# A change to a kernel

A Trainium2 kernel in raw Bass. Each change is traced through the code before it is run; then its result is given, and at the end why.

## The inputs

From the reference program:

~~~python
kernel_name = 'mk_seq_preln_d1_jaxref_r8_5037b3'
~~~

The reference program's inputs, by name, type and shape:

~~~text
L0_attn_x: float32 [8, 512, 128]
L0_attn_norm_w: float32 [128]
L0_attn_Wq: float32 [128, 128]
L0_attn_Wk: float32 [128, 128]
L0_attn_Wv: float32 [128, 128]
L0_attn_Wqf: float32 [8, 16]
L0_attn_Wkf: float32 [8, 16]
L0_attn_Wout: float32 [256, 128]
L0_ffn_gate_W: float32 [128, 8]
L0_ffn_mlp_W1: float32 [4, 128, 512]
L0_ffn_mlp_b1: float32 [4, 512]
L0_ffn_mlp_W2: float32 [4, 512, 128]
L0_ffn_mlp_b2: float32 [4, 128]
L0_ffn_kan_ln_g0: float32 [4, 128]
L0_ffn_kan_ln_b0: float32 [4, 128]
L0_ffn_kan_sl_W0: float32 [4, 1024, 256]
L0_ffn_kan_sl_b0: float32 [4, 256]
L0_ffn_kan_ln_g1: float32 [4, 256]
L0_ffn_kan_ln_b1: float32 [4, 256]
L0_ffn_kan_sl_W1: float32 [4, 2048, 128]
L0_ffn_kan_sl_b1: float32 [4, 128]
~~~

## The kernel

This version passes the check below. Parts that the changes do not touch are left out, as marked.

~~~python
from contextlib import ExitStack
import concourse.bass as bass
from concourse import mybir
ALU = mybir.AluOpType
ACT = mybir.ActivationFunctionType
AX = mybir.AxisListType
F32 = mybir.dt.float32
F16 = mybir.dt.float16
BF16 = mybir.dt.bfloat16
I32 = mybir.dt.int32
P = 128
B, T, D = 8, 512, 128
H, DH, FEAT = 16, 8, 16
NT = T // P
WIN = 64
WQ = P + WIN
HG = 4
NHG = H // HG
LN_EPS, RMS_EPS, LIN_EPS = 1e-5, 1e-6, 1e-6
NEG = -1e30
E, E2 = 8, 4
# ... lines 22 to 27 stand in the diff
GRID_LO, GRID_HI = -1.2, 0.2
KR = 3 * DH
SHIFT_ROW = KR
# ... lines 31 to 57 left out
SLOTS = 3
# ... lines 59 to 69 left out
def transformer_kernel(nc, x, norm_w, Wq, Wk, Wv, Wqf, Wkf, Wout, gate_W, mW1, mb1, mW2, mb2,
                       g0, b0, kW0, kb0, g1, b1, kW1, kb1, grid, out):
    with ExitStack() as ctx:
        def sb(name, shape, dt=F32):
            return ctx.enter_context(nc.sbuf_tensor(name, shape, dt))
        def sem(name):
            return ctx.enter_context(nc.semaphore(name))
        identf = sb("identf", [P, P])
# ... lines 78 to 99 left out
        stack = [[sb(f"stack{s}{u}", [P, H * T], F16) for s in range(3)] for u in range(2)]
# ... lines 101 to 103 left out
        stats2c = sb("stats2c", [P, 1])
# ... lines 105 to 114 left out
        Pb = sb("Pb", [P, 2, 5120])
# ... lines 116 to 136 left out
        cnt_i = sb("cnt_i", [1, E], I32)
        n_i = sb("n_i", [1, 2], I32)
        kp_raw = sb("kp_raw", [P, E2, 6])
        kp_all = sb("kp_all", [P, E2, 27])
        grid_sb = sb("grid_sb", [P, G])
        pad_rec = Pb[:, 0, 0:2 * E * TOK // P].bitcast(I32)
# ... lines 143 to 165 stand in the diff
        h2_d = nc.dram_tensor("h2_d", [TOK + TS, D], F32, kind="Internal").ap()
        n2_d = nc.dram_tensor("n2_d", [TOK + TS, D], F32, kind="Internal").ap()
        acc_d = nc.dram_tensor("acc_d", [TOK + TS, D], F32, kind="Internal").ap()
        slot_d = nc.dram_tensor("slot_d", [E * TOK, 2], I32, kind="Internal").ap()
        kp_d = nc.dram_tensor("kp_d", [E2, P, 27], F32, kind="Internal").ap()
        kb_d = nc.dram_tensor("kb_d", [E2, F2 + D], F32, kind="Internal").ap()
# ... lines 172 to 216 left out
        slots_done = sem("slots_done")
        pads_ready = sem("pads_ready")
        pads_stored = sem("pads_stored")
# ... lines 220 to 236 stand in the diff
        out_rows, h2_rows, n2_rows = (a[0:TOK].rearrange("(b t p) d -> b p t d", b=B, p=P)
                                      for a in (acc_d, h2_d, n2_d))
        def slot(job):
            return ring[:, job % SLOTS]
        def fill_no(job, i):
            return i * USES + (job // SLOTS + 1)
        def wait_filled(eng, job, i):
            eng.wait_ge(filled[job % SLOTS], fill_no(job, i))
        def wait_freed(eng, job, i):
            if job >= SLOTS or not isinstance(i, int):
                eng.wait_ge(freed[job % SLOTS], i * USES + job // SLOTS)
# ... lines 248 to 251 left out
        def batch_no(i, u, per, off):
            return i * (2 * per) + (u * per + off)
        def load_counts(eng):
# ... lines 255 to 260 stand in the diff
        PAD_DMAS = 16 * 6
        blk = ctx.enter_context(nc.Block())
        @blk.sync
        def _(sp):
            sp.sem_inc(mrow_loaded, LEAD_DMA)
            sp.sem_inc(rows_stored, LEAD_DMA)
# ... lines 267 to 282 left out
            sp.dma_start(kb_raw[:, :, 0:F2], kb0.unsqueeze(0)).then_inc(kp_loaded, 16)
            sp.dma_start(kb_raw[:, :, F2:], kb1.unsqueeze(0)).then_inc(kp_loaded, 16)
            sp.dma_start(grid_sb[:], grid.unsqueeze(0).to_broadcast([P, G])).then_inc(kp_loaded, 16)
# ... lines 286 to 311 left out
            with sp.Fori(0, B // 2) as i:
                for s, n, k, u in SCHED:
# ... lines 314 to 325 left out
                    if s == "logit":
                        rows = bass.ds(b, 1)
# ... lines 328 to 339 left out
            n_kind = load_counts(sp)
            def tile_slots(kind, k):
                per = E2 * TOK // TS
                at = sp.value_load(tab_i[0:1, kind, 0, bass.ds(k, 1)], min_val=kind * per, max_val=kind * per + per - 1)
                e = sp.value_load(tab_i[0:1, kind, 1, bass.ds(k, 1)], min_val=kind * E2, max_val=kind * E2 + E2 - 1)
                return bass.ds(e - kind * E2, 1), slot_d.rearrange("(n p q) w -> n p q w", p=P, q=Q4)[bass.ds(at, 1)].rearrange(
                    "a p q w -> (a p) q w")
# ... lines 347 to 378 stand in the diff
        @blk.gpsimd
        def _(pool):
            count = [0]
            def link(ins, i=0, per=0):
                count[0] += 1
                ins.then_inc(pool_chain, 1)
                pool.wait_ge(pool_chain, i * per + count[0])
            pool.sem_inc(slots_done, LEAD)
# ... lines 387 to 412 left out
            half, ln_eps, rms_eps, minus, one = (consts[:, k, :] for k in range(5))
# ... lines 414 to 444 left out
            last = pool.memset(carry[:, 0:1], 0.0)
            last.then_inc(pads_ready, 1)
# ... lines 447 to 449 left out
            with pool.Fori(0, B // 2) as i:
                for s, n, k, u in SCHED:
                    b = i * 2 + u
                    if s == "lin":
                        for cp in range(2):
                            pool.wait_ge(dm_ready, batch_no(i, u, 8, 2 * n + cp + 1))
                            pd = Pb[:, n % 2, 1024 * cp:1024 * (cp + 1)]
                            pool.tensor_tensor(pd, pd, pd, ALU.mult).then_inc(pd_ready, 1)
# ... lines 458 to 462 left out
                    if s == "total":
                        pool.wait_ge(rec_ready, batch_no(i, u, 1, 1))
                        pool.sem_inc(pool_at, 1)
                        for t in range(NT):
                            for c in range(2):
                                pool.indirect_dma_start(
                                    slot_d, bass.IndirectOffsetOnAxis(ap=pos[:, t, c:c + 1], axis=0),
                                    rec[:, t, c, :], None).then_inc(slots_stored, 16)
                        pool.wait_ge(slots_stored, batch_no(i, u, 128, 128))
                        pool.sem_inc(slots_done, 1)
            assert count[0] - start == POOL_PER, count[0] - start
# ... lines 474 to 527 stand in the diff
            act.sem_inc(pw_ready, LEAD)
            act.sem_inc(y_out[1], LEAD)
            act.wait_ge(prep_mm, 1)
            act.activation(w_T[:], slot(0)[:, 0, 0:D], ACT.Copy).then_inc(act_prep, 1)
            act.wait_ge(prep_mm, 2)
            act.activation(w_u[:], slot(1)[:, 0, 0:D], ACT.Copy).then_inc(act_prep, 1)
            def front(s, bf, u, job, i):
                wait_filled(act, job, i)
                src = slot(job)
                if s == "hT":
                    act.activation(hT[:], src[:, 0, :], ACT.Copy).then_inc(freed[job % SLOTS], 1)
                if s in SPLIT:
                    if s == "q" and not isinstance(bf, int):
                        act.wait_ge(hl_stored, bf * 32)
                    act.activation(hi[:, SPLIT.index(s), :], src[:, 0, :], ACT.Copy).then_inc(hi_ready, 1)
                if s == "v":
                    act.activation(vaug[:, u, :, :, 0:DH], src[:, 0, :].rearrange(
                        "p (t h d) -> p t h d", t=NT, h=H), ACT.Copy).then_inc(freed[job % SLOTS], 1)
# ... lines 546 to 548 left out
            with act.Fori(0, B // 2) as i:
                for s, n, k, u in SCHED:
# ... lines 551 to 553 left out
                    if s == "mT":
# ... lines 555 to 557 left out
                        act.activation(mT16[:], slot(job)[0:H, 0, :], ACT.Copy).then_inc(mT_ready, 1)
                        act.wait_ge(mT_ready, batch_no(i, u, 1, 1))
                        act.sem_inc(freed[job % SLOTS], 1)
                    if s == "lin":
                        for j in range(HG):
# ... lines 563 to 566 left out
                            act.activation(Pb[:, n % 2, 2048 + 768 * j:2048 + 768 * (j + 1)].rearrange(
                                "p (k q) -> p k q", k=2), slot(job)[:, :, 0:384], ACT.Square,
                                bias=1.0).then_inc(freed[job % SLOTS], 1)
                    if s == "win":
                        for c in range(NT):
# ... lines 572 to 582 left out
                            act.sem_inc(freed[job % SLOTS], 1)
# ... lines 584 to 587 left out
                    if s in ("ycT", "h2T"):
                        job = JOBS[(s, n, 0, u)]
                        wait_filled(act, job, i)
                        if s == "ycT":
                            act.activation(ycT[:], slot(job)[:], ACT.Copy).then_inc(freed[job % SLOTS], 1)
                        else:
                            act.activation(h2T[:], slot(job)[:, 0, :], ACT.Copy).then_inc(freed[job % SLOTS], 1)
                    if s == "rank":
# ... lines 596 to 629 stand in the diff
            def link(ins, i=0, per=0):
                count[0] += 1
                ins.then_inc(dve_chain, 1)
                dve.wait_ge(dve_chain, i * per + count[0])
            dve.sem_inc(y_out[0], LEAD)
# ... lines 635 to 639 left out
            dve.memset(pv[:], 0.0).then_inc(const_ready, 1)
# ... lines 641 to 647 left out
            dve.tensor_scalar(w_n[:, 3, :], w_raw[:, 0, :], nw[:], None, ALU.mult).then_inc(prep_dve, 1)
            dve.wait_ge(prep_mm, 1)
            dve.tensor_tensor(m_blk[:], slot(0)[:, 1, 0:P], block[:], ALU.mult).then_inc(prep_dve, 1)
# ... lines 651 to 663 left out
            def normed(bf, u):
                dve.wait_ge(coef_ready, bf + 1)
                for t in range(NT):
                    last = dve.tensor_scalar(hn[:, t, :], xb[:, t, :], c1[:, 2, t:t + 1],
# ... lines 668 to 849 left out
            for kind in range(2):
# ... lines 851 to 860 left out
                link2(dve.tensor_scalar(tab_f[:, 6, kind], tab_f[:, 4, kind], float((kind + 1) * E2 * TOK // TS - 1),
                                        None, ALU.min))
                link2(dve.tensor_copy(tab_i[:, kind, 0], tab_f[:, 6, kind]))
                link2(dve.tensor_scalar(tab_i[:, kind, 1], tab_i[:, kind, 0], (TOK // TS).bit_length() - 1, None,
                                        ALU.logical_shift_right))
                link2(dve.tensor_copy(n_i[:, kind:kind + 1], tab_e[:, 4, E2 * kind + 3:E2 * kind + 4]))
# ... lines 867 to 917 stand in the diff
            pe.wait_ge(const_ready, 3)
            pe.wait_ge(prep_dve, 1)
            pe.transpose(slot(0)[:, 0, 0:P], w_n[:, 3, :], identf[:])
# ... lines 921 to 924 left out
            pe.matmul(slot(1)[:, 0, 0:D], w_T[:], m_blk[:], start=True, stop=True).then_inc(prep_mm, 1)
            pe.wait_ge(act_prep, 2)
            def front(s, bf, u, job, i, first):
# ... lines 928 to 933 left out
                dst = slot(job)
                if s == "hT":
                    for t in range(NT):
                        mm = pe.transpose(dst[:, 0, P * t:P * (t + 1)], hn[:, t, :], identf[:])
                if s in SPLIT:
                    w = {"q": w_n[:, 0, :], "k": w_n[:, 1, :], "u": w_u[:]}[s]
                    mm = pe.matmul(dst[:, 0, :], w, hT[:], start=True, stop=True)
                if s == "v":
                    for t in range(NT):
                        mm = pe.matmul(dst[:, 0, P * t:P * (t + 1)], hT[:, P * t:P * (t + 1)], w_n[:, 2, :],
                                       start=True, stop=True)
                mm.then_inc(filled[job % SLOTS], 1)
# ... lines 946 to 948 left out
            with pe.Fori(0, B // 2) as i:
                for s, n, k, u in SCHED:
# ... lines 951 to 1066 left out
                    if s == "out":
# ... lines 1068 to 1071 left out
                        for t in range(NT):
                            for kind in range(2):
                                mm = pe.matmul(slot(job)[:, 0, P * t:P * (t + 1)], ycT[:, kind, P * t:P * (t + 1)],
                                               wout[:, kind, :], start=(kind == 0), stop=(kind == 1))
                        mm.then_inc(filled[job % SLOTS], 1)
                    if s == "h2T":
# ... lines 1078 to 1080 left out
                        for t in range(NT):
                            mm = pe.transpose(slot(job)[:, 0, P * t:P * (t + 1)], h2[:, t, :], identf[:])
                        mm.then_inc(filled[job % SLOTS], 1)
                    if s == "logit":
# ... lines 1085 to 1088 left out
                        for t in range(NT):
                            mm = pe.matmul(slot(job)[:, 0, 8 * t:8 * (t + 1)], h2T[:, P * t:P * (t + 1)], gate[:],
                                           start=True, stop=True)
                        mm.then_inc(filled[job % SLOTS], 1)
                    if s == "rank":
# ... lines 1094 to 1096 left out
                        for t in range(NT):
                            for t2 in range(t + 1):
                                mm = pe.matmul(slot(job)[:, 0, E * t:E * (t + 1)], upper[:] if t2 == t else ones_bf[:],
                                               sel[:, t2, :], start=(t2 == 0), stop=(t2 == t))
                        mm.then_inc(filled[job % SLOTS], 1)
                    if s == "total":
                        job = JOBS[(s, n, 0, u)]
                        wait_freed(pe, job, i)
                        for t in range(NT):
                            mm = pe.matmul(slot(job)[:, 0, 0:E], ones_bf[:], sel[:, t, :], start=(t == 0),
# ... lines 1107 to 1180 stand in the diff
    from concourse.bass_utils import run_bass_kernel_spmd as run
    nc = bacc.Bacc("TRN2", target_bir_lowering=False, num_devices=1)
    names = ["L0_attn_x", "L0_attn_norm_w", "L0_attn_Wq", "L0_attn_Wk", "L0_attn_Wv", "L0_attn_Wqf",
# ... lines 1184 to 1190 left out
        args.append(nc.dram_tensor(name, a.shape, mybir.dt.from_np(a.dtype), kind="ExternalInput").ap())
# ... lines 1192 to 1196 left out
~~~

## The check

Each version is built for the chip and then run in the instruction-level simulator with its race detector on. The run must end, and the outputs must be finite and agree with the reference within bounds. A version can fail by a data race, a semaphore race, a deadlock, NaN or inf, wrong values, a read of memory that it has not written, or a refusal by the build. The simulator fills memory that was never written with NaN and refuses most reads of bytes that still belong to an earlier tile.

## Change 1, to the kernel above

~~~diff
--- before.py
+++ after.py
@@ -22,6 +22,8 @@
 F, F2, G = 512, 256, 8
 TS = 512
 Q4 = TS // P
+SIGS = 4
+STEPS = (G, 2 * G)
 RECS = 4
 TOK = B * T
 TILES = 20
@@ -143,23 +145,28 @@
         zero_rows = Pb[:, 0, 512:512 + TS * D // P]
         kb_raw = Pb[0:1, 0, 1024:1024 + E2 * (F2 + D)].rearrange("p (e n) -> p e n", e=E2)
         ones1 = sb("ones1", [1, P])
-        kprm = sb("kprm", [P, 2, 27])
-        kbias = sb("kbias", [1, 2, F2 + D])
-        mprm = sb("mprm", [P, 2, F // P])
+        kprm = sb("kprm", [P, RECS, 27])
+        mprm = sb("mprm", [P, RECS, F // P])
         mbias = sb("mbias", [1, 2, D])
-        trec = sb("trec", [P, RECS, Q4, 2], I32)
+        trec = sb("trec", [P, 2, RECS, Q4, 2], I32)
         zst = sb("zst", [P, Q4, 6])
         zmv = sb("zmv", [P, Q4, 2])
         zc = sb("zc", [P, 6, Q4])
         kconst = sb("kconst", [P, 3, Q4])
-        area = [[stack[u][m][:].bitcast(F32) for m in range(3)] for u in range(2)]
-        wbuf = [area[0][0], area[0][1]]
-        sig = area[0][2].rearrange("p (r n) -> p r n", r=8)
-        bas = area[1][0].rearrange("p (r n) -> p r n", r=8)
-        zn = area[1][1][:, 0:Q4 * F2].rearrange("p (q f) -> p q f", q=Q4)
-        xg = area[1][1][:, 1024:2048].rearrange("p (a q d) -> p a q d", a=2, q=Q4)
-        ysb = area[1][1][:, 2048:3072].rearrange("p (a q d) -> p a q d", a=2, q=Q4)
-        mxs = area[1][1][:, 3072:3584]
+        space = [stack[u][m][:].bitcast(F32) for u in range(2) for m in range(3)]
+        space += [Pb[:, 0, 0:4096], Pb[:, 1, 0:4096]]
+        kbias = [Pb[0:1, r // 2, 4096 + (F2 + D) * (r % 2):4096 + (F2 + D) * (r % 2 + 1)] for r in range(RECS)]
+        kw = [space[0], space[1]]
+        basis = [space[2 + z].rearrange("p (r n) -> p r n", r=G) for z in range(2)]
+        sig = [space[4][:, 2048 * z:2048 * (z + 1)].rearrange("p (r n) -> p r n", r=SIGS) for z in range(2)]
+        k_rows, m_rows = (space[5][:, 2048 * z:2048 * z + 1024].rearrange("p (a q d) -> p a q d", a=2, q=Q4)
+                          for z in range(2))
+        k_res, m_res = (space[5][:, 2048 * z + 1024:2048 * (z + 1)].rearrange("p (a q d) -> p a q d", a=2, q=Q4)
+                        for z in range(2))
+        zn = space[6][:, 0:Q4 * F2].rearrange("p (q f) -> p q f", q=Q4)
+        mw = [space[6][:, 1024 * (1 + z):1024 * (2 + z)] for z in range(2)]
+        mxs = space[6][:, 3072:3072 + TS]
+        gelu = space[7].rearrange("p (r n) -> p r n", r=2 * (F // P))
         ring = ctx.enter_context(nc.psum_tensor("ring", [P, SLOTS, 2, 512], F32))
         pv = ctx.enter_context(nc.psum_tensor("pv", [P, 2, 512], F32))
         hl_d = nc.dram_tensor("hl_d", [2, P, 3, T], F16, kind="Internal").ap()
@@ -220,17 +227,16 @@
         kp_loaded = sem("kp_loaded")
         kp_ready = sem("kp_ready")
         table_ready = sem("table_ready")
-        k_w, k_x, m_w, m_x = ([sem(f"{name}{u}") for u in range(2)] for name in ("k_w", "k_x", "m_w", "m_x"))
-        k_rec, m_rec = ([sem(f"{name}{u}") for u in range(RECS)] for name in ("k_rec", "m_rec"))
-        k_added, m_added = sem("k_added"), sem("m_added")
-        k_xT, k_sig, k_bas, k_mm = sem("k_xT"), sem("k_sig"), sem("k_bas"), sem("k_mm")
-        k_st, k_cf, k_zn, k_hT, k_y, k_add = (sem("k_st"), sem("k_cf"), sem("k_zn"), sem("k_hT"),
-                                             sem("k_y"), sem("k_add"))
+        k_w0, k_w1, k_x, m_w1, m_w2, m_x = ([sem(f"{name}_{u}") for u in range(2)] for name in (
+            "k_w0", "k_w1", "k_x", "m_w1", "m_w2", "m_x"))
+        k_rec, m_rec = ([sem(f"{name}_{u}") for u in range(RECS)] for name in ("k_rec", "m_rec"))
+        k_xT, k_hT, k_st2, k_st, k_cf, k_zn, k_y, k_add, k_added = (
+            sem(name) for name in ("k_xT", "k_hT", "k_st2", "k_st", "k_cf", "k_zn", "k_y", "k_add", "k_added"))
+        k_sig, k_bas, k_mm = ([sem(f"{name}{z}") for z in range(2)] for name in ("k_sig", "k_bas", "k_mm"))
+        m_xT, m_xs, m_h, m_g, m_mm, m_y, m_add, m_added = (
+            sem(name) for name in ("m_xT", "m_xs", "m_h", "m_g", "m_mm", "m_y", "m_add", "m_added"))
         pool_at = sem("pool_at")
-        kan_start = sem("kan_start")
-        m_xT, m_xs, m_h, m_g, m_mm, m_y, m_add = (sem("m_xT"), sem("m_xs"), sem("m_h"), sem("m_g"),
-                                                  sem("m_mm"), sem("m_y"), sem("m_add"))
-        k_st2 = sem("k_st2")
+        mlps_done = sem("mlps_done")
         all_added = sem("all_added")
         copied = sem("copied")
         x_rows = x.rearrange("b (t p) d -> b p t d", p=P)
@@ -255,6 +261,12 @@
             eng.wait_ge(table_ready, 1)
             return [eng.value_load(n_i[0:1, kind:kind + 1], min_val=0, max_val=TILES) for kind in range(2)]
         LEAD, LEAD_DMA = 1, 16
+        TILE_LEAD = 4
+        def tile_no(k, per=1, part=None, back=0):
+            return k * per + ((TILE_LEAD - back) * per + (per if part is None else part))
+        def tile_lead(eng, *sems):
+            for s_, per in sems:
+                eng.sem_inc(s_, TILE_LEAD * per)
         def use_no(buffers, i, u, per):
             return i * (RECS // buffers * per) + (u // buffers + 1) * per
         W_DMAS = 10
@@ -347,32 +359,37 @@
             with sp.Fori(0, TILES // RECS) as i:
                 for u in range(RECS):
                     k = i * RECS + u
+                    w = mw[u % 2]
                     with sp.If(k < n_kind[0]):
                         e, rows = tile_slots(0, k)
-                        sp.wait_ge(m_added, k)
-                        sp.dma_start(trec[:, u], rows).then_inc(m_rec[u % RECS], 16)
-                        sp.wait_ge(m_y, k)
-                        sp.dma_start(wbuf[u % 2][:, 0:F], mW1[e].rearrange("a p n -> (a p) n")).then_inc(m_w[u % 2], 16)
-                        sp.dma_start(wbuf[u % 2][:, F:2 * F].rearrange("p (f n) -> p f n", f=F // P),
-                                     mW2[e].rearrange("a (f p) n -> (a p) f n", p=P)).then_inc(m_w[u % 2], 16)
+                        sp.wait_ge(m_added, tile_no(k, back=RECS))
+                        sp.dma_start(trec[:, 0, u], rows).then_inc(m_rec[u], 16)
+                        sp.wait_ge(m_g, tile_no(k, F // P, back=2))
+                        sp.dma_start(w[:, 0:F], mW1[e].rearrange("a p n -> (a p) n")).then_inc(m_w1[u % 2], 16)
                         with nc.allow_non_contiguous_dma(reason="512 words"):
-                            sp.dma_start(mprm[:, u % 2], mb1[e].rearrange("a (f p) -> (a p) f", p=P)).then_inc(m_w[u % 2], 16)
-                        sp.dma_start(mbias[:, u % 2], mb2[e]).then_inc(m_w[u % 2], 16)
-            sp.wait_ge(kan_start, 1)
+                            sp.dma_start(mprm[:, u], mb1[e].rearrange("a (f p) -> (a p) f", p=P)
+                                         ).then_inc(m_w1[u % 2], 16)
+                        sp.wait_ge(m_y, tile_no(k, back=2))
+                        sp.dma_start(w[:, F:2 * F].rearrange("p (f n) -> p f n", f=F // P),
+                                     mW2[e].rearrange("a (f p) n -> (a p) f n", p=P)).then_inc(m_w2[u % 2], 16)
+                        sp.dma_start(mbias[:, u % 2], mb2[e]).then_inc(m_w2[u % 2], 16)
             with sp.Fori(0, TILES // RECS) as i:
                 for u in range(RECS):
                     k = i * RECS + u
+                    w = kw[u % 2]
                     with sp.If(k < n_kind[1]):
                         e, rows = tile_slots(1, k)
-                        sp.wait_ge(k_added, k)
-                        sp.dma_start(trec[:, u], rows).then_inc(k_rec[u % RECS], 16)
-                        sp.wait_ge(k_y, k)
-                        sp.dma_start(wbuf[u % 2][:, 0:2048].rearrange("p (g n) -> p g n", g=G),
-                                     kW0[e].rearrange("a (p g) n -> (a p) g n", g=G)).then_inc(k_w[u % 2], 16)
-                        sp.dma_start(wbuf[u % 2][:, 2048:4096].rearrange("p (f x) -> p f x", f=2),
-                                     kW1[e].rearrange("a (f p g) n -> (a p) f (g n)", f=2, g=G)).then_inc(k_w[u % 2], 16)
-                        sp.dma_start(kprm[:, u % 2], kp_d[e].rearrange("a p c -> (a p) c")).then_inc(k_w[u % 2], 16)
-                        sp.dma_start(kbias[:, u % 2], kb_d[e]).then_inc(k_w[u % 2], 16)
+                        sp.wait_ge(k_added, tile_no(k, back=RECS))
+                        sp.dma_start(trec[:, 1, u], rows).then_inc(k_rec[u], 16)
+                        sp.wait_ge(k_zn, tile_no(k, back=2))
+                        sp.dma_start(w[:, 0:2048].rearrange("p (g n) -> p g n", g=G),
+                                     kW0[e].rearrange("a (p g) n -> (a p) g n", g=G)).then_inc(k_w0[u % 2], 16)
+                        sp.dma_start(kprm[:, u], kp_d[e].rearrange("a p c -> (a p) c")).then_inc(k_w0[u % 2], 16)
+                        sp.dma_start(kbias[u], kb_d[e]).then_inc(k_w0[u % 2], 16)
+                        sp.wait_ge(k_y, tile_no(k, back=2))
+                        sp.dma_start(w[:, 2048:4096].rearrange("p (f x) -> p f x", f=2),
+                                     kW1[e].rearrange("a (f p g) n -> (a p) f (g n)", f=2, g=G)
+                                     ).then_inc(k_w1[u % 2], 16)
             sp.wait_ge(all_added, 1)
             sp.dma_start(out.rearrange("b t d -> (b t) d"), acc_d[0:TOK]).then_inc(copied, 16)
             sp.wait_ge(copied, 16)
@@ -474,54 +491,62 @@
             n_kind = load_counts(pool)
             pool.wait_ge(rows_stored, LEAD_DMA + 48 * B)
             pool.wait_ge(pads_stored, PAD_DMAS)
-            pool.sem_inc(m_added, 2)
-            def gather(rows, i, u, rec_sem, xT_sem, x_sem):
+            tile_lead(pool, (m_added, 1), (k_added, 1), (k_cf, 6))
+            def gather(kind, i, u):
+                source, rec_sem, xT_sem, x_sem, dst = ((h2_d, m_rec, m_xT, m_x, m_rows),
+                                                       (n2_d, k_rec, k_xT, k_x, k_rows))[kind]
                 pool.wait_ge(rec_sem[u % RECS], use_no(RECS, i, u, 16))
-                pool.wait_ge(xT_sem, i * RECS + u)
+                pool.wait_ge(xT_sem, tile_no(i * RECS + u, back=2))
                 pool.sem_inc(pool_at, 1)
                 for q in range(Q4):
-                    pool.indirect_dma_start(xg[:, u % 2, q, :], None, rows, bass.IndirectOffsetOnAxis(
-                        ap=trec[:, u % RECS, q, 0:1], axis=0)).then_inc(x_sem[u % 2], 16)
-            def scatter_add(i, u, y_sem, add_sem, added):
-                k = i * RECS + u
-                pool.wait_ge(y_sem, k + 2)
-                pool.wait_ge(add_sem, k * 64)
+                    pool.indirect_dma_start(dst[:, u % 2, q, :], None, source, bass.IndirectOffsetOnAxis(
+                        ap=trec[:, kind, u % RECS, q, 0:1], axis=0)).then_inc(x_sem[u % 2], 16)
+            def scatter_add(kind, i, u):
+                y_sem, add_sem, added, src = ((m_y, m_add, m_added, m_res), (k_y, k_add, k_added, k_res))[kind]
+                k = i * RECS + u
+                pool.wait_ge(y_sem, tile_no(k))
+                pool.sem_inc(pool_at, 1)
+                for q in range(Q4):
+                    pool.indirect_dma_start(acc_d, bass.IndirectOffsetOnAxis(ap=trec[:, kind, u, q, 0:1], axis=0),
+                                            src[:, u % 2, q, :], None, compute_op=ALU.add).then_inc(add_sem, 16)
+                pool.wait_ge(add_sem, k * 64 + 64)
                 pool.sem_inc(added, 1)
-                for q in range(Q4):
-                    pool.indirect_dma_start(acc_d, bass.IndirectOffsetOnAxis(ap=trec[:, u, q, 0:1], axis=0),
-                                            ysb[:, u % 2, q, :], None, compute_op=ALU.add).then_inc(add_sem, 16)
-            with pool.If(n_kind[0] > 0):
-                gather(h2_d, 0, 0, m_rec, m_xT, m_x)
+            def hidden_coefficients(i, u):
+                k = i * RECS + u
+                pool.wait_ge(k_st, tile_no(k))
+                for c, (a, b_, op) in enumerate((
+                        (zmv[:, :, 1], kconst[:, 0, :], ALU.mult), (zc[:, 0, :], kconst[:, 2, :], ALU.add),
+                        (zc[:, 1, :], half, ALU.pow), (zc[:, 2, :], kconst[:, 1, :], ALU.mult),
+                        (zmv[:, :, 0], zc[:, 3, :], ALU.mult), (zc[:, 4, :], minus, ALU.mult))):
+                    pool.tensor_tensor(zc[:, c, :], a, b_, op).then_inc(k_cf, 1)
+                    if c < 5:
+                        pool.wait_ge(k_cf, tile_no(k, 6, c + 1))
+            for u in range(2):
+                with pool.If(n_kind[0] > u):
+                    gather(0, 0, u)
             with pool.Fori(0, TILES // RECS) as i:
                 for u in range(RECS):
                     k = i * RECS + u
-                    with pool.If(k + 1 < n_kind[0]):
-                        gather(h2_d, i, u + 1, m_rec, m_xT, m_x)
+                    with pool.If(k + 2 < n_kind[0]):
+                        gather(0, i, u + 2)
                     with pool.If(k < n_kind[0]):
-                        scatter_add(i, u, m_y, m_add, m_added)
-            pool.wait_ge(m_add, n_kind[0] * 64)
-            pool.sem_inc(kan_start, 1)
-            pool.sem_inc(k_added, 2)
+                        scatter_add(0, i, u)
+            for u in range(2):
+                with pool.If(n_kind[1] > u):
+                    gather(1, 0, u)
             with pool.If(n_kind[1] > 0):
-                gather(n2_d, 0, 0, k_rec, k_xT, k_x)
+                hidden_coefficients(0, 0)
+            with pool.If(n_kind[1] > 2):
+                gather(1, 0, 2)
             with pool.Fori(0, TILES // RECS) as i:
                 for u in range(RECS):
                     k = i * RECS + u
                     with pool.If(k + 1 < n_kind[1]):
-                        gather(n2_d, i, u + 1, k_rec, k_xT, k_x)
+                        hidden_coefficients(i, u + 1)
+                    with pool.If(k + 3 < n_kind[1]):
+                        gather(1, i, u + 3)
                     with pool.If(k < n_kind[1]):
-                        pool.wait_ge(k_st, k + 1)
-                        for c, (a, b_, op) in enumerate((
-                                (zmv[:, :, 1], kconst[:, 0, :], ALU.mult),
-                                (zc[:, 0, :], kconst[:, 2, :], ALU.add),
-                                (zc[:, 1, :], half, ALU.pow),
-                                (zc[:, 2, :], kconst[:, 1, :], ALU.mult),
-                                (zmv[:, :, 0], zc[:, 3, :], ALU.mult),
-                                (zc[:, 4, :], minus, ALU.mult))):
-                            pool.tensor_tensor(zc[:, c, :], a, b_, op).then_inc(k_cf, 1)
-                            pool.wait_ge(k_cf, k * 6 + c + 1)
-                        scatter_add(i, u, k_y, k_add, k_added)
-            pool.wait_ge(k_add, n_kind[1] * 64)
+                        scatter_add(1, i, u)
             pool.sem_inc(all_added, 1)
         @blk.scalar
         def _(act):
@@ -596,34 +621,59 @@
                         act.wait_ge(gap_ready, batch_no(i, u, 1, 1))
                         act.activation(sc[:, 7, :], sc[:, 6, :], ACT.Exp).then_inc(exp_ready, 1)
             n_kind = load_counts(act)
+            tile_lead(act, (m_xs, 1), (m_g, F // P), (k_sig[0], G), (k_sig[1], 2 * G))
+            def copy_rows(i, u):
+                k = i * RECS + u
+                act.wait_ge(m_xT, tile_no(k))
+                act.wait_ge(m_h, tile_no(k, F // P, back=1))
+                act.activation(mxs, pv[:, 0, :], ACT.Copy).then_inc(m_xs, 1)
+            def hidden(i, u):
+                k = i * RECS + u
+                act.wait_ge(m_w1[u % 2], use_no(2, i, u, 32))
+                act.wait_ge(m_mm, tile_no(k, back=2))
+                for f in range(F // P):
+                    act.wait_ge(m_h, tile_no(k, F // P, f + 1))
+                    act.activation(gelu[:, 4 * (u % 2) + f, :], ring[:, f // 2, f % 2, :], ACT.Gelu,
+                                   bias=mprm[:, u % RECS, f:f + 1]).then_inc(m_g, 1)
+            with act.If(n_kind[0] > 0):
+                copy_rows(0, 0)
+                hidden(0, 0)
+            with act.If(n_kind[0] > 1):
+                copy_rows(0, 1)
             with act.Fori(0, TILES // RECS) as i:
                 for u in range(RECS):
                     k = i * RECS + u
-                    with act.If(k < n_kind[0]):
-                        act.wait_ge(m_w[u % 2], use_no(2, i, u, 64))
-                        act.wait_ge(m_xT, k + 2)
-                        act.activation(mxs, pv[:, 0, :], ACT.Copy).then_inc(m_xs, 1)
-                        act.wait_ge(m_mm, k)
-                        for f in range(F // P):
-                            act.wait_ge(m_h, k * 4 + f + 1)
-                            act.activation(bas[:, f, :], ring[:, f // 2, f % 2, :], ACT.Gelu,
-                                           bias=mprm[:, u % 2, f:f + 1]).then_inc(m_g, 1)
+                    with act.If(k + 1 < n_kind[0]):
+                        hidden(i, u + 1)
+                    with act.If(k + 2 < n_kind[0]):
+                        copy_rows(i, u + 2)
+            def sigmoids(z, i, u):
+                k = i * RECS + u
+                if z == 0:
+                    act.wait_ge(k_w0[u % 2], use_no(2, i, u, 48))
+                    act.wait_ge(k_xT, tile_no(k))
+                else:
+                    act.wait_ge(k_hT, tile_no(k))
+                for g in range(STEPS[z]):
+                    f = g // G
+                    act.wait_ge(k_bas[z], tile_no(k, STEPS[z], g + 1 - SIGS))
+                    prm = kprm[:, u % RECS]
+                    if z == 0:
+                        src, scale, bias = pv[:, 0, :], prm[:, 0:1], prm[:, 1 + g:2 + g]
+                    else:
+                        src, scale, bias = ring[:, 1, f, :], prm[:, 9 + f:10 + f], prm[:, 11 + g:12 + g]
+                    act.activation(sig[z][:, g % SIGS, :], src, ACT.Sigmoid, bias=bias, scale=scale
+                                   ).then_inc(k_sig[z], 1)
+            for u in range(2):
+                with act.If(n_kind[1] > u):
+                    sigmoids(0, 0, u)
             with act.Fori(0, TILES // RECS) as i:
                 for u in range(RECS):
                     k = i * RECS + u
                     with act.If(k < n_kind[1]):
-                        act.wait_ge(k_w[u % 2], use_no(2, i, u, 64))
-                        for g in range(3 * G):
-                            if g == 0:
-                                act.wait_ge(k_xT, k + 2)
-                            if g == G:
-                                act.wait_ge(k_hT, k + 1)
-                            act.wait_ge(k_bas, k * 24 + g + 1)
-                            src = pv[:, 0, :] if g < G else ring[:, 1, g // G - 1, :]
-                            scale = kprm[:, u % 2, 0:1] if g < G else kprm[:, u % 2, 8 + g // G:9 + g // G]
-                            bias = kprm[:, u % 2, 1 + g:2 + g] if g < G else kprm[:, u % 2, 3 + g:4 + g]
-                            act.activation(sig[:, g % 8, :], src, ACT.Sigmoid, bias=bias, scale=scale
-                                           ).then_inc(k_sig, 1)
+                        sigmoids(1, i, u)
+                    with act.If(k + 2 < n_kind[1]):
+                        sigmoids(0, i, u + 2)
         @blk.vector
         def _(dve):
             count = [0]
@@ -867,51 +917,76 @@
             dve.wait_ge(slots_done, LEAD + B)
             dve.sem_inc(table_ready, 1)
             n_kind = load_counts(dve)
-            dve.sem_inc(m_y, 1)
-            dve.sem_inc(k_y, 1)
-            dve.sem_inc(k_bas, 8)
+            tile_lead(dve, (m_y, 1), (k_y, 1), (k_st2, 1), (k_st, 1), (k_zn, 1), (k_bas[0], G), (k_bas[1], 2 * G))
             weight = trec[:].bitcast(F32)
-            def weighted(u, factor, done):
+            def weighted(kind, i, u):
+                k = i * RECS + u
+                rec_sem, added, mm_sem, per, dst, y_sem = (
+                    (m_rec, m_added, m_mm, 1, m_res, m_y), (k_rec, k_added, k_mm[1], 2 * G, k_res, k_y))[kind]
+                dve.wait_ge(rec_sem[u], use_no(RECS, i, u, 16))
+                dve.wait_ge(added, tile_no(k, back=2))
+                dve.wait_ge(mm_sem, tile_no(k, per))
                 for q in range(Q4):
-                    last = dve.tensor_scalar(ysb[:, u % 2, q, :], pv[:, 1, P * q:P * (q + 1)], weight[:, u, q, 1:2],
-                                             factor, ALU.mult, ALU.mult)
-                last.then_inc(done, 1)
+                    last = dve.tensor_scalar(dst[:, u % 2, q, :], pv[:, 1, P * q:P * (q + 1)],
+                                             weight[:, kind, u, q, 1:2], (1.0, -4.0)[kind], ALU.mult, ALU.mult)
+                last.then_inc(y_sem, 1)
+            def basis_functions(z, i, u, steps):
+                k = i * RECS + u
+                for g in steps:
+                    dve.wait_ge(k_sig[z], tile_no(k, STEPS[z], g + 1))
+                    dve.wait_ge(k_mm[z], tile_no(k, STEPS[z], g + 1 - G))
+                    s_ = sig[z][:, g % SIGS, :]
+                    dve.scalar_tensor_tensor(basis[z][:, g % G, :], s_, -1.0, s_, ALU.add, ALU.mult
+                                             ).then_inc(k_bas[z], 1)
+            def z_rows(q):
+                return ring[:, 0, q // 2, F2 * (q % 2):F2 * (q % 2 + 1)]
+            def hidden_stats(i, u):
+                k = i * RECS + u
+                dve.wait_ge(k_mm[0], tile_no(k, G))
+                for q in range(Q4):
+                    last = dve.bn_stats(zst[:, q, :], z_rows(q))
+                last.then_inc(k_st2, 1)
+                dve.wait_ge(k_st2, tile_no(k))
+                dve.tensor_copy(stats2c[:], zst[:, 0, 0:1])
+                for q in range(Q4):
+                    last = dve.bn_aggr(zmv[:, q, :], zst[:, q, :])
+                last.then_inc(k_st, 1)
+            def hidden_norm(i, u):
+                k = i * RECS + u
+                dve.wait_ge(k_cf, tile_no(k, 6))
+                dve.wait_ge(k_hT, tile_no(k, back=1))
+                for q in range(Q4):
+                    last = dve.tensor_scalar(zn[:, q, :], z_rows(q), zc[:, 3, q:q + 1], zc[:, 5, q:q + 1],
+                                             ALU.mult, ALU.add)
+                last.then_inc(k_zn, 1)
             with dve.Fori(0, TILES // RECS) as i:
                 for u in range(RECS):
                     k = i * RECS + u
                     with dve.If(k < n_kind[0]):
-                        dve.wait_ge(m_rec[u % RECS], use_no(RECS, i, u, 16))
-                        dve.wait_ge(m_added, k + 2)
-                        dve.wait_ge(m_mm, k + 1)
-                        weighted(u, 1.0, m_y)
+                        weighted(0, i, u)
+            with dve.If(n_kind[1] > 0):
+                basis_functions(0, 0, 0, range(G))
+                hidden_stats(0, 0)
+                hidden_norm(0, 0)
+            with dve.If(n_kind[1] > 1):
+                basis_functions(0, 0, 1, range(G))
             with dve.Fori(0, TILES // RECS) as i:
                 for u in range(RECS):
                     k = i * RECS + u
                     with dve.If(k < n_kind[1]):
-                        for g in range(3 * G):
-                            if g == G:
-                                dve.wait_ge(k_mm, k * 24 + G + 8)
-                                for q in range(Q4):
-                                    last = dve.bn_stats(zst[:, q, :], ring[:, 0, q // 2, F2 * (q % 2):F2 * (q % 2 + 1)])
-                                last.then_inc(k_st2, 1)
-                                dve.wait_ge(k_st2, k + 1)
-                                dve.tensor_copy(stats2c[:], zst[:, 0, 0:1])
-                                for q in range(Q4):
-                                    last = dve.bn_aggr(zmv[:, q, :], zst[:, q, :])
-                                last.then_inc(k_st, 1)
-                                dve.wait_ge(k_cf, k * 6 + 6)
-                                for q in range(Q4):
-                                    last = dve.tensor_scalar(zn[:, q, :], ring[:, 0, q // 2, F2 * (q % 2):F2 * (q % 2 + 1)],
-                                                             zc[:, 3, q:q + 1], zc[:, 5, q:q + 1], ALU.mult, ALU.add)
-                                last.then_inc(k_zn, 1)
-                            dve.wait_ge(k_sig, k * 24 + g + 1)
-                            dve.wait_ge(k_mm, k * 24 + g + 1)
-                            dve.scalar_tensor_tensor(bas[:, g % 8, :], sig[:, g % 8, :], -1.0, sig[:, g % 8, :],
-                                                     ALU.add, ALU.mult).then_inc(k_bas, 1)
-                        dve.wait_ge(k_rec[u % RECS], use_no(RECS, i, u, 16))
-                        dve.wait_ge(k_added, k + 2)
-                        dve.wait_ge(k_mm, k * 24 + 24 + 8)
-                        weighted(u, -4.0, k_y)
+                        basis_functions(1, i, u, range(0, G))
+                    with dve.If(k + 1 < n_kind[1]):
+                        hidden_stats(i, u + 1)
+                    with dve.If(k < n_kind[1]):
+                        basis_functions(1, i, u, range(G, G + 2))
+                    with dve.If(k + 1 < n_kind[1]):
+                        hidden_norm(i, u + 1)
+                    with dve.If(k < n_kind[1]):
+                        basis_functions(1, i, u, range(G + 2, 2 * G))
+                    with dve.If(k + 2 < n_kind[1]):
+                        basis_functions(0, i, u + 2, range(G))
+                    with dve.If(k < n_kind[1]):
+                        weighted(1, i, u)
         @blk.tensor
         def _(pe):
             pe.sem_inc(pv_done, LEAD)
@@ -1107,74 +1182,103 @@
                                            stop=(t == NT - 1))
                         mm.then_inc(filled[job % SLOTS], 1)
             n_kind = load_counts(pe)
-            pe.sem_inc(m_xT, 1)
-            pe.sem_inc(k_xT, 1)
-            def rows_transposed(u):
+            tile_lead(pe, (m_xT, 1), (m_h, F // P), (m_mm, 1), (k_xT, 1), (k_hT, 1), (k_mm[0], G), (k_mm[1], 2 * G))
+            def rows_transposed(kind, i, u):
+                k = i * RECS + u
+                x_sem, rows, xT_sem = ((m_x, m_rows, m_xT), (k_x, k_rows, k_xT))[kind]
+                pe.wait_ge(x_sem[u % 2], use_no(2, i, u, 64))
+                pe.wait_ge(*((m_xs, tile_no(k, back=1)) if kind == 0 else (k_sig[0], tile_no(k, G, back=1))))
                 for q in range(Q4):
-                    mm = pe.transpose(pv[:, 0, P * q:P * (q + 1)], xg[:, u % 2, q, :], identf[:])
-                return mm
+                    mm = pe.transpose(pv[:, 0, P * q:P * (q + 1)], rows[:, u % 2, q, :], identf[:])
+                mm.then_inc(xT_sem, 1)
+            def bias_row(dst, copies, row, n):
+                pe.matmul(dst.rearrange("p (q d) -> p q d", q=copies), ones1[:],
+                          row.unsqueeze(1).to_broadcast([1, copies, n]), start=True, stop=True)
+            def mlp_first(i, u):
+                k = i * RECS + u
+                pe.wait_ge(m_w1[u % 2], use_no(2, i, u, 32))
+                pe.wait_ge(m_xs, tile_no(k))
+                pe.wait_ge(m_g, tile_no(k, F // P, back=1))
+                for f in range(F // P):
+                    pe.matmul(ring[:, f // 2, f % 2, :], mw[u % 2][:, P * f:P * (f + 1)], mxs,
+                              start=True, stop=True).then_inc(m_h, 1)
+            def mlp_second(i, u):
+                k = i * RECS + u
+                pe.wait_ge(m_w2[u % 2], use_no(2, i, u, 32))
+                pe.wait_ge(m_y, tile_no(k, back=1))
+                bias_row(pv[:, 1, :], Q4, mbias[:, u % 2], D)
+                for f in range(F // P):
+                    pe.wait_ge(m_g, tile_no(k, F // P, f + 1))
+                    for q in range(Q4):
+                        mm = pe.matmul(pv[:, 1, P * q:P * (q + 1)], gelu[:, 4 * (u % 2) + f, P * q:P * (q + 1)],
+                                       mw[u % 2][:, F + D * f:F + D * (f + 1)], start=False, stop=True,
+                                       skip_group_check=True)
+                mm.then_inc(m_mm, 1)
+            with pe.If(n_kind[0] > 0):
+                rows_transposed(0, 0, 0)
+                mlp_first(0, 0)
+            with pe.If(n_kind[0] > 1):
+                rows_transposed(0, 0, 1)
             with pe.Fori(0, TILES // RECS) as i:
                 for u in range(RECS):
                     k = i * RECS + u
+                    with pe.If(k + 1 < n_kind[0]):
+                        mlp_first(i, u + 1)
+                    with pe.If(k + 2 < n_kind[0]):
+                        rows_transposed(0, i, u + 2)
                     with pe.If(k < n_kind[0]):
-                        pe.wait_ge(m_x[u % 2], use_no(2, i, u, 64))
-                        pe.wait_ge(m_xs, k)
-                        rows_transposed(u % 2).then_inc(m_xT, 1)
-                        pe.wait_ge(m_w[u % 2], use_no(2, i, u, 64))
-                        pe.wait_ge(m_g, k * 4)
-                        pe.wait_ge(m_xs, k + 1)
-                        for f in range(F // P):
-                            pe.matmul(ring[:, f // 2, f % 2, :], wbuf[u % 2][:, P * f:P * (f + 1)], mxs,
-                                      start=True, stop=True).then_inc(m_h, 1)
-                        pe.wait_ge(m_y, k + 1)
-                        pe.matmul(pv[:, 1, :].rearrange("p (q d) -> p q d", q=Q4), ones1[:],
-                                  mbias[:, u % 2].unsqueeze(1).to_broadcast([1, Q4, D]), start=True, stop=True)
-                        for f in range(F // P):
-                            pe.wait_ge(m_g, k * 4 + f + 1)
-                            for q in range(Q4):
-                                mm = pe.matmul(pv[:, 1, P * q:P * (q + 1)], bas[:, f, P * q:P * (q + 1)],
-                                               wbuf[u % 2][:, F + D * f:F + D * (f + 1)], start=False, stop=True,
-                                               skip_group_check=True)
-                        mm.then_inc(m_mm, 1)
-            pe.wait_ge(m_y, n_kind[0] + 1)
-            pe.sem_inc(k_mm, 8)
+                        mlp_second(i, u)
+            pe.wait_ge(m_y, n_kind[0] + TILE_LEAD)
+            pe.sem_inc(mlps_done, 1)
+            def kan_first(i, u):
+                k = i * RECS + u
+                pe.wait_ge(k_w0[u % 2], use_no(2, i, u, 48))
+                pe.wait_ge(k_zn, tile_no(k, back=1))
+                for bk in range(2):
+                    bias_row(ring[:, 0, bk, :], 2, kbias[u % RECS][:, 0:F2], F2)
+                for g in range(G):
+                    pe.wait_ge(k_bas[0], tile_no(k, G, g + 1))
+                    for q in range(Q4):
+                        mm = pe.matmul(ring[:, 0, q // 2, F2 * (q % 2):F2 * (q % 2 + 1)],
+                                       basis[0][:, g, P * q:P * (q + 1)], kw[u % 2][:, F2 * g:F2 * (g + 1)],
+                                       start=False, stop=True, skip_group_check=True)
+                    mm.then_inc(k_mm[0], 1)
+            def hidden_transposed(i, u):
+                k = i * RECS + u
+                pe.wait_ge(k_zn, tile_no(k))
+                pe.wait_ge(k_sig[1], tile_no(k, 2 * G, back=1))
+                for f in range(2):
+                    for q in range(Q4):
+                        mm = pe.transpose(ring[:, 1, f, P * q:P * (q + 1)], zn[:, q, P * f:P * (f + 1)], identf[:])
+                mm.then_inc(k_hT, 1)
+            def kan_second(i, u):
+                k = i * RECS + u
+                pe.wait_ge(k_w1[u % 2], use_no(2, i, u, 16))
+                pe.wait_ge(k_y, tile_no(k, back=1))
+                bias_row(pv[:, 1, :], Q4, kbias[u % RECS][:, F2:], D)
+                for g in range(2 * G):
+                    pe.wait_ge(k_bas[1], tile_no(k, 2 * G, g + 1))
+                    for q in range(Q4):
+                        mm = pe.matmul(pv[:, 1, P * q:P * (q + 1)], basis[1][:, g % G, P * q:P * (q + 1)],
+                                       kw[u % 2][:, 2048 + D * g:2048 + D * (g + 1)], start=False, stop=True,
+                                       skip_group_check=True)
+                    mm.then_inc(k_mm[1], 1)
+            with pe.If(n_kind[1] > 0):
+                rows_transposed(1, 0, 0)
+                kan_first(0, 0)
+            with pe.If(n_kind[1] > 1):
+                rows_transposed(1, 0, 1)
             with pe.Fori(0, TILES // RECS) as i:
                 for u in range(RECS):
                     k = i * RECS + u
                     with pe.If(k < n_kind[1]):
-                        w0 = wbuf[u % 2][:, 0:2048].rearrange("p (g n) -> p g n", g=G)
-                        w1 = wbuf[u % 2][:, 2048:4096].rearrange("p (g n) -> p g n", g=2 * G)
-                        pe.wait_ge(k_x[u % 2], use_no(2, i, u, 64))
-                        pe.wait_ge(k_sig, k * 24)
-                        rows_transposed(u % 2).then_inc(k_xT, 1)
-                        pe.wait_ge(k_w[u % 2], use_no(2, i, u, 64))
-                        pe.wait_ge(k_zn, k)
-                        for bk in range(2):
-                            pe.matmul(ring[:, 0, bk, :].rearrange("p (q f) -> p q f", q=2), ones1[:],
-                                      kbias[:, u % 2, 0:F2].unsqueeze(1).to_broadcast([1, 2, F2]),
-                                      start=True, stop=True)
-                        for g in range(G):
-                            pe.wait_ge(k_bas, k * 24 + g + 1 + 8)
-                            for q in range(Q4):
-                                mm = pe.matmul(ring[:, 0, q // 2, F2 * (q % 2):F2 * (q % 2 + 1)],
-                                               bas[:, g % 8, P * q:P * (q + 1)], w0[:, g, :], start=False,
-                                               stop=True, skip_group_check=True)
-                            mm.then_inc(k_mm, 1)
-                        pe.wait_ge(k_zn, k + 1)
-                        for f in range(2):
-                            for q in range(Q4):
-                                mm = pe.transpose(ring[:, 1, f, P * q:P * (q + 1)], zn[:, q, P * f:P * (f + 1)],
-                                                  identf[:])
-                        mm.then_inc(k_hT, 1)
-                        pe.wait_ge(k_y, k + 1)
-                        pe.matmul(pv[:, 1, :].rearrange("p (q d) -> p q d", q=Q4), ones1[:],
-                                  kbias[:, u % 2, F2:].unsqueeze(1).to_broadcast([1, Q4, D]), start=True, stop=True)
-                        for g in range(2 * G):
-                            pe.wait_ge(k_bas, k * 24 + G + g + 1 + 8)
-                            for q in range(Q4):
-                                mm = pe.matmul(pv[:, 1, P * q:P * (q + 1)], bas[:, g % 8, P * q:P * (q + 1)],
-                                               w1[:, g, :], start=False, stop=True, skip_group_check=True)
-                            mm.then_inc(k_mm, 1)
+                        hidden_transposed(i, u)
+                    with pe.If(k + 1 < n_kind[1]):
+                        kan_first(i, u + 1)
+                    with pe.If(k + 2 < n_kind[1]):
+                        rows_transposed(1, i, u + 2)
+                    with pe.If(k < n_kind[1]):
+                        kan_second(i, u)
 def kernel(**inputs):
     import numpy as np
     import concourse.bacc as bacc
~~~

### Trace

1. The diff, hunk by hunk.
   - Constants: `SIGS = 4`, `STEPS = (8, 16)`.
   - Buffers: `kprm` and `mprm` get RECS slots, `trec` gains a kind axis, and `kbias`, `mw`, `mxs`, `zn`, `gelu` move into `Pb`. `kw`, `basis`, `sig`, `k_rows`, `m_rows` and the results sit in `stack`.
   - Semaphores: weights split into `w0/w1` and `w1/w2`, `k_sig/k_bas/k_mm` split per layer, `kan_start` removed, `mlps_done` added.
   - Helpers: `tile_no`, `tile_lead`.
   - sync: load waits look back 2 or 4 tiles, and the KAN loop loses its `kan_start` wait.
   - gpsimd: gathers run 2 or 3 tiles ahead, coefficients 1 ahead, and each scatter is waited for.
   - scalar, vector, tensor: the tile loops become software pipelines with prologues.

2. Sizes. A stack buffer is 16*512 F16 = 4096 F32. `kw` uses 4096, `basis` 8*512, `sig` 2*4*512, rows plus results 4*1024. In `Pb[:,0]`: `zn` 0:1024, `mw` 1024:3072, `mxs` 3072:3584; in `Pb[:,1]`: `gelu` 8*512 = 4096. `kbias` starts at 4096 and its second slot ends at 4096+768 = 4864, below 5120. Nothing overlaps. The removed `kbias` tensor frees 3072 bytes, and `kprm`, `trec` and `mprm` add under 400.

3. Counters. `tile_no(k)` is k+5, which with lead 4 means tile k is done; `back=2` gives k+3, so tile k-2. For `m_g`, per 4: lead 16, `back=2` is 4k+12, met at k=0 and k=1; k=2 needs 20, which is tile 0. For `k_bas[0]` at g=0, k=0 the wait is 32+1-4 = 29, met by lead 32; g=4 needs 33, the first real step. For `k_mm[1]` the wait is 16k+64+g-7: at g=8, k=0 it is 65, one real step. Each lead is issued by the engine that later increments that counter, so no second source appears.

4. DMA semaphores. Can tile k+2's increments reach a wait for tile k? `k_w0` carries 3 DMAs, 48; reuse follows `k_zn(k)`, which follows both the ScalarE and the PE wait. `k_w1` reuse follows `k_y(k)`, `m_w1` follows `m_g(k)`, `m_w2` follows `m_y(k)`. `x_sem` reuse follows `xT(k)`, after PE's wait. `rec_sem[u]` reuse follows `added(k-4)`. With u+2=5, `use_no(2,0,5,64)` is 192, the third use of the odd buffer. Each is closed by its gate.

5. Buffer reuse, MLP. `mxs` is rewritten after `m_h` of the previous tile; `pv` bank 0 after `m_xs`; ring banks after all four `m_g`; `gelu` half after `m_mm(k-2)`; `m_res` after `m_added(k-2)`, and that increment now follows `pool.wait_ge(add_sem, k * 64 + 64)`. `pv` bank 1 is rewritten after `m_y(k-1)`. ScalarE reads ring bank f while PE writes f+1, a different bank; the Trainium skill's PSUM page makes collisions a matter of the same bank and quadrant.

6. Buffer reuse, KAN. Ring slot 0 waits `k_zn(k-1)`, slot 1 waits all 16 `k_sig[1]` of k-1, `pv` bank 0 waits all 8 `k_sig[0]`. `zn` waits `k_hT(k-1)`. Can the coefficients of k+1 overwrite `zc` while `hidden_norm(k)` reads it? They wait `k_st(k+1)`; those stats wait `k_mm[0](k+1)`, and `kan_first(k+1)` waited `k_zn(k)`. The same chain covers `zmv` and `zst`. `kprm[u]` and `kbias[u]` wait `k_added(k-4)`, past `kan_second(k-4)`.

7. Accumulation. Bias matmuls with `start=True` cover a whole bank, and the following ones add. No other start enters `pv` bank 1 or ring slot 0 between them: the transposes go to `pv` bank 0 and ring slot 1. That matches the zero-region rule of the skill's PSUM page.

8. Deadlock, MLP. In loop k PE runs first(k+1), transpose(k+2), second(k). The transpose needs gather(k+2), which needs sync to finish tile k+1, hence `m_y(k-1)` and `m_g(k-1)`, both produced by loop k-1; and `m_added(k-2)`, already scattered. ScalarE's copy(k+1) precedes hidden(k+1) and follows hidden(k), as first(k+1) needs. For k=0: prologue tiles 0 and 1 are loaded on leads alone, and tile 2's record needs only leads, so gather(2) needs just `m_xT(0)`. No cycle.

9. Deadlock, KAN. Pool's gather(k+3) needs sync past tile k+2, so `k_y(k)`. Does VectorE's loop k need pool work placed after that gather? `basis_functions(0, k+2)` uses gather(k+2), issued in pool loop k-1; `hidden_norm(k+1)` uses coefficients issued just before gather(k+3); `weighted(k)` needs `k_added(k-2)`. None is later. VectorE's stats(k+1) sit after second-layer steps 0..7 and need `kan_first(k+1)`, whose basis was made in VectorE loop k-1. Steps 8 and 9 need `kan_second(k)` steps 0 and 1, which PE issues after `kan_first(k+1)` and transpose(k+2); that transpose waits `k_sig[0](k+1)`, made in ScalarE loop k-1 or its prologue. On the last trip the If guards drop k+1, k+2, k+3 consistently on every engine.

10. The removed `kan_start`. Early KAN loads enter `trec[:, 1]`, `kw`, `kprm` and `kbias`, which no MLP access uses. They read `kp_d` and `kb_d`; their stores and waits are in lines left out. Sync still passes `table_ready`, and for k>=2 MLP tiles its `m_y` waits follow pool's `pads_stored` wait through gather, PE and VectorE. On TensorE, `pe.wait_ge(m_y, n_kind[0] + TILE_LEAD)` keeps KAN out of ring and `pv` until the MLP is read out. Scatters of the two kinds stay ordered by pool's per-tile completion wait.

11. `Pb` and `stack[1][2]` as new tile-phase storage. Their attention-phase readers feed the outputs that lead to routing, slots and `slots_done`, which VectorE awaits before `table_ready`. Some of those links are in lines left out; the printed part shows the chain end, `dve.wait_ge(slots_done, LEAD + B)`. Each new operand is SBUF or PSUM as its engine may use: pool touches only SBUF (`zc`, `zmv`, `kconst`), and PE's one-row bias operands start at partition 0 like `ones1`.

12. Weighing: no fault was followed to a failure. The riskiest new access is sync's early load of `mw` into `Pb`, closed by `table_ready` behind `slots_done`; next is gather(k+3) ahead of scatter(k), closed in step 9. The forecast is a pass, with residual risk in the unprinted front-phase links.

Verdict before the run: it passes the check (chance of passing: 83 in 100).

### Result

The version passed the check.

## Why change 1 passed

A near version deadlocked:

~~~text
DeadlockException: Deadlock detected!
simulate(): machine quiescent with 9 timeline(s) still parked — deadlock:
  Core 0: PL waits for DVE, DVE waits for PE, PE waits for PL.
  The program has branches, so an instruction said to be still to come may never run.
  Core 0: PL is stuck at I-1237 (EventSemaphore, just before kernel.py:510): m_y (Sem197) is 4 and must be >= 5. DVE I-3980 (TensorScalarPtr, kernel.py:930) would add 1, but comes 3 instructions after I-3977, where DVE is stuck; 3 more instructions would add to it.
[cut]
~~~

From that version to this one:

~~~diff
--- before.py
+++ after.py
@@ -528,8 +528,8 @@
                 for u in range(RECS):
                     k = i * RECS + u
+                    with pool.If(k + 2 < n_kind[0]):
+                        gather(0, i, u + 2)
                     with pool.If(k < n_kind[0]):
                         scatter_add(0, i, u)
-                    with pool.If(k + 2 < n_kind[0]):
-                        gather(0, i, u + 2)
             for u in range(2):
                 with pool.If(n_kind[1] > u):
~~~

The place most easily broken is Pool's order in the MLP loop. On trip k TensorE runs `mlp_first(i, u + 1)`, then `rows_transposed(0, i, u + 2)`, then `mlp_second(i, u)`. The transpose waits on `m_x`, which only gather k+2 brings to the count needed, so that gather must not stand behind anything that needs `mlp_second` of tile k.

Here `gather(0, i, u + 2)` precedes `scatter_add(0, i, u)`. For k=0 the gather needs its record and `m_xT` at 5, which is tile 0's transpose from TensorE's prologue. The transpose of tile 2 can then run, then `mlp_second`, `weighted` and the scatter.

The near version exchanged these two blocks. Its message has Pool stuck with `m_y` at 4, needing 5. The 4 is the lead and 5 is `tile_no(0)`, the wait in `scatter_add` of tile 0. VectorE is stuck 3 instructions before I-3980; `weighted` has four `tensor_scalar` instructions, so it likely waits there on `m_mm`. TensorE waits for Pool, likely in the transpose of tile 2 on `m_x[0]`. The message names these three engine waits; the last two semaphores are read from the code.

The deciding rule comes from the code: each engine takes its list in order, so a producer may not queue behind a wait that its consumer's later work must meet.

On a chip. No chip run of this version is shown, and a pass in the simulator leaves that open.

The trace in hindsight. The forecast was right. Step 8 decided it for the MLP: it runs TensorE's order and finds "gather(2) needs just `m_xT(0)`". It does not say that Pool issues that gather before the scatter of tile 0, the one fact the near version reverses; only for KAN did steps 9 and 12 treat that order.

The counts recompute: `m_g` 4k+12, first basis wait 29, `k_mm[1]` 65, `use_no(2,0,5,64)` 192, `kbias` end 4864.

Steps 10 and 11 rested on left-out lines for the `kp_d` and `kb_d` stores and for the earlier readers of `Pb` and `stack`. The passing run settles those doubts for the simulator's checks.

To carry over. When loops are software-pipelined across engines, place each prefetch against the same queue's wait for the current tile's result, and check whether the consumer needs that prefetch before it can produce the result.
